# A change to a kernel

A Trainium2 kernel in raw Bass. Each change is traced through the code before it is run; then its result is given, and at the end why.

## The inputs

From the reference program:

~~~python
kernel_name = 'mk_gnn_preln_d4_gnn_r8_d888a6'
~~~

The reference program's inputs, by name, type and shape:

~~~text
x: float32 [6250, 256]
src: int32 [106250]
dst: int32 [106250]
edge_attr_64: float32 [106250, 64]
edge_weight: float32 [106250]
L0_gnn_fw1: float32 [256, 64]
L0_gnn_fb1: float32 [256]
L0_gnn_fw2: float32 [256, 256]
L0_gnn_fb2: float32 [256]
L0_gnn_w1: float32 [256, 256]
L0_gnn_w2: float32 [256, 256]
L0_gnn_b2: float32 [256]
L0_gnn_w3: float32 [256, 256]
L0_gnn_b3: float32 [256]
L1_gnn_W0: float32 [256, 256]
L1_gnn_att_src0: float32 [1, 8, 32]
L1_gnn_att_dst0: float32 [1, 8, 32]
L1_gnn_b0: float32 [256]
L1_gnn_W1: float32 [64, 256]
L1_gnn_att_src1: float32 [1, 1, 64]
L1_gnn_att_dst1: float32 [1, 1, 64]
L1_gnn_b1: float32 [64]
L2_gnn_W: float32 [256, 256]
L2_gnn_b: float32 [256]
L3_gnn_W1: float32 [256, 64]
L3_gnn_b1: float32 [64]
L3_gnn_g1: float32 [64]
L3_gnn_be1: float32 [64]
L3_gnn_W2: float32 [64, 2]
L3_gnn_b2: float32 [2]
L3_gnn_g2: float32 [2]
L3_gnn_be2: float32 [2]
L3_gnn_Wd: float32 [2, 256]
L3_gnn_bd: float32 [256]
~~~

## The kernel

This version passes the check below. Parts that the changes do not touch are left out, as marked.

~~~python
from contextlib import ExitStack, contextmanager
import concourse.bass as bass
from concourse import mybir
F32 = mybir.dt.float32
I32 = mybir.dt.int32
U32 = mybir.dt.uint32
U8 = mybir.dt.uint8
ALU = mybir.AluOpType
ACT = mybir.ActivationFunctionType
AX = mybir.AxisListType
P = 128
N = 6250
# ... lines 13 to 15 left out
PLANES = KH + 1
# ... lines 17 to 21 left out
GT = 4
# ... lines 23 to 26 left out
CN = CT * P
# ... lines 28 to 30 left out
PEEL = 5
PAD_DST = 6300
NW = NP
HEADS = 8
# ... lines 35 to 45 left out
SEG = GT * NB
# ... lines 47 to 81 left out
class Phase:
# ... lines 83 to 93 left out
    def ps(self, name, cols, rows=P):
        return self.stack.enter_context(self.nc.psum_tensor(f"{self.tag}_{name}", [rows, cols], F32))
# ... lines 96 to 144 left out
class Norm:
    def __init__(self, ph, shared, ring=2):
        self.ph, self.nc, self.shared, self.ring = ph, ph.nc, shared, ring
# ... lines 148 to 155 left out
        psT = ph.ps("psT", 2 * CT * D)
# ... lines 157 to 180 left out
    def deviations(self, act, c):
# ... lines 182 to 186 left out
        self.nc.scalar.activation(self.rstd[c.p][:, :], self.std[c.p][:, :], ACT.Exp,
# ... lines 188 to 206 left out
def psum_pair(ph, name):
    ps = ph.ps(name, 2 * CT * D)
    return [ps[:, p * CT * D:(p + 1) * CT * D] for p in range(2)]
def wait_stored(eng, ph, stored, c, each=16):
# ... lines 211 to 231 left out
def constants(nc, dram, sh):
    with Phase(nc, "const") as ph:
# ... lines 234 to 239 left out
        with nc.Block() as block:
# ... lines 241 to 257 left out
            def _(dve):
# ... lines 259 to 262 left out
                nc.vector.tensor_copy(sh["part"][:, :], part_i[:, :])
# ... lines 264 to 270 left out
def embed0(nc, dram, sh, acc):
    with Phase(nc, "n0") as ph:
# ... lines 273 to 288 left out
        with nc.Block() as block:
# ... lines 290 to 316 left out
            def _(dve):
# ... lines 318 to 327 left out
                def step(at):
                    if at(0) and isinstance(at(0).n, int) and at(0).n == 3:
                        penalties()
                    if at(0):
# ... lines 332 to 334 left out
                        if isinstance(c.n, int) and 0 < c.n < PEEL:
                            part = NW // (PEEL - 1)
                            nc.vector.memset(acc[:, :, (c.n - 1) * part:c.n * part], 0.0).then_inc(cleared, 1)
# ... lines 338 to 363 left out
def gather_all(nc, pool, ph, sh, table, rows, idx, used, per, idx_done, gathered):
    def indices(it, q):
        nc.gpsimd.tensor_copy(idx[q][:, :], sh["src_sb"][:, bass.ds(it * SEG, SEG)]).then_inc(idx_done, 1)
# ... lines 367 to 386 left out
def select_group(nc, sel, sh, g):
    col = sh["rel"][:, bass.ds(g * GT, GT)]
    return nc.vector.tensor_tensor(sel, sh["iota"][:, :].unsqueeze(1).to_broadcast([P, GT, P]),
                                   col.unsqueeze(2).to_broadcast([P, GT, P]), ALU.is_equal)
# ... lines 391 to 417 left out
def edges_schnet(nc, dram, sh, acc):
    with Phase(nc, "l0") as ph:
# ... lines 420 to 429 left out
        idx = [ph.sb(f"idx{i}", [P, SEG], I32) for i in range(2)]
# ... lines 431 to 435 left out
        psz = ph.ps("psz", 2 * KH * 512)
        psw = ph.ps("psw", 1024)
        psa = ph.ps("psa", 1024)
        S = ph.sem
# ... lines 440 to 448 left out
        w_done = S("w_done", 4)
# ... lines 450 to 453 left out
        added = S("added", GT)
        ph.begin()
        with nc.Block() as block:
# ... lines 457 to 480 left out
            def _(act):
# ... lines 482 to 485 left out
                with act.Fori(0, ITERS) as it:
                    for b in range(NB):
# ... lines 488 to 501 left out
                        nc.scalar.activation(m[:, :, :], m[:, :, :], ACT.Exp, scale=-1.0).then_inc(exp_done, 1)
# ... lines 503 to 505 left out
            def _(dve):
# ... lines 507 to 531 left out
                def bias(it, b, h):
                    g = it * NB + b
                    dve.wait_ge(w_done, 2 * g + h + 5)
# ... lines 535 to 546 left out
                def add(it, b, bases, t):
# ... lines 548 to 550 left out
                    dve.wait_ge(added, GT * g + t + GT)
                    a = acc[:, :, bass.ds(bases[t], P)]
                    nc.vector.tensor_tensor(a, a, psa[:, t * D:(t + 1) * D].rearrange("p (k r) -> p k r", k=KH),
                                            ALU.add).then_inc(added, 1)
                def softplus(it, b):
                    g = it * NB + b
                    dve.wait_ge(ln_done, g + 1)
                    dve.wait_ge(w_done, 2 * g + 2)
# ... lines 559 to 597 left out
            def _(pe):
# ... lines 599 to 614 left out
                def filters(it, b):
                    g = it * NB + b
                    pe.wait_ge(ssp_done, g + 3)
                    for h in range(2):
# ... lines 619 to 623 left out
                        last.then_inc(w_done, 1)
                def windows(it, b):
                    g = it * NB + b
                    pe.wait_ge(sel_done, g + 1)
                    for h in range(2):
                        pe.wait_ge(msg_done, 2 * g + h + 2 * NB + 1)
                        pe.wait_ge(added, GT * g + 2 * h + 2)
                        for t in (2 * h, 2 * h + 1):
                            for k in range(KH):
                                last = nc.tensor.matmul(psa[:, t * D + k * P:t * D + (k + 1) * P],
# ... lines 634 to 650 left out
def nodes_schnet(nc, dram, sh, acc):
    with Phase(nc, "n1") as ph:
# ... lines 653 to 663 left out
        S = ph.sem
# ... lines 665 to 678 left out
        with nc.Block() as block:
# ... lines 680 to 718 left out
            def _(act):
                act.preload_act_table_set(EXP_LN)
                def step(at):
                    if at(3):
# ... lines 723 to 725 left out
                        att_ps = nm.psT[c.p][:, 0:CT * 2 * HEADS].rearrange("p (t n) -> p t n", n=2 * HEADS)
                        nc.scalar.activation(O[c.p][:, :, D:D + HEADS], att_ps[:, :, 0:HEADS], ACT.Copy)
                        wait_stored(act, ph, a_stored, c)
                        nc.scalar.activation(A[c.p][:, :, :], att_ps, ACT.Copy).then_inc(a_done, 1)
                    if at(2):
                        nm.deviations(act, at(2))
                    if at(0):
# ... lines 733 to 735 left out
                        for k in range(KH):
                            last = nc.scalar.activation(ssp[c.p][:, k, :], psO[c.p][:, k * CN:(k + 1) * CN], ACT.Exp,
# ... lines 738 to 747 left out
            def _(dve):
# ... lines 749 to 757 left out
                def softplus(c):
# ... lines 759 to 762 left out
                    for k in range(KH):
                        part = ssp[c.p][:, k, :]
                        last = nc.vector.scalar_tensor_tensor(out=part, in0=psO[c.p][:, k * CN:(k + 1) * CN],
                                                              scalar=b2[:, k:k + 1], in1=part, op0=ALU.add, op1=ALU.max)
# ... lines 767 to 807 left out
                                                start=(f == 0), stop=(f == KH - 1))
                last.then_inc(watt_mm, 1)
                pe.wait_ge(bias_done, 1)
                pe.wait_ge(watt_done, 1)
                def hidden(c):
                    pe.wait_ge(y_added, c.n + 1)
                    for k in range(KH):
                        for f in range(KH):
                            last = nc.tensor.matmul(psO[c.p][:, k * CN:(k + 1) * CN], w2[:, f, k * P:(k + 1) * P],
                                                    acc[:, f, bass.ds(c.n * CN, CN)],
                                                    start=(f == 0), stop=(f == KH - 1))
                    last.then_inc(z_done, 1)
                def output(c):
                    pe.wait_ge(ssp_done, c.n + 1)
                    pe.wait_ge(o_done, c.n + 1)
                    project(nc, psO[c.p], ssp[c.p], w3).then_inc(y_done, 1)
                def tables(c, ahead):
                    pe.wait_ge(nm.hT_done, c.n + 3)
                    if ahead:
                        pe.wait_ge(ssp_done, ahead.n + 1)
                    for t in range(CT):
                        for k in range(KH):
                            nc.tensor.matmul(nm.psT[c.p][:, t * 2 * HEADS:(t + 1) * 2 * HEADS],
                                             nm.hT[c.p][:, k, t * P:(t + 1) * P], watt[:, k, :],
                                             start=(k == 0), stop=(k == KH - 1))
                    project(nc, psO[c.p], nm.hT[c.p], wg).then_inc(mm_done, 1)
                def step(at):
                    if at(0):
                        hidden(at(0))
                    if at(2):
                        pe.wait_ge(a_done, at(2).n + 1)
                        nm.transpose(pe, at(2))
                    if at(1):
                        output(at(1))
                    if at(2):
                        tables(at(2), at(0))
                staggered(pe, step, 2)
def edges_gat(nc, dram, sh, acc):
    W2 = 2 * HEADS
# ... lines 847 to 852 stand in the diff
        pass_on, pass_back = ph.sb("pass_on", [HEADS, 2, TILES]), ph.sb("pass_back", [HEADS, TILES])
        rows = [ph.sb(f"rows{i}", [P, SEG, DW]) for i in range(RING)]
        sel = [ph.sb(f"sel{i}", [P, SEG, P]) for i in range(2)]
        wx = [ph.sb(f"wx{i}", [P, SEG * WC + P - WC]) for i in range(2)]
        win = [ph.sb(f"win{i}", [P, GT, W2]) for i in range(2 * NB)]
        sel_t = [ph.sb(f"sel_t{i}", [P, RUN]) for i in range(2)]
        rel_b = [ph.sb(f"rel_b{i}", [P, NB * RUN], U8) for i in range(2)]
        minus = ph.sb("minus", [P, 1])
        pen = [ph.sb(f"pen{i}", [P, 2, P]) for i in range(2)]
        scan, full, both = ph.sb("scan", [P, 2, P]), ph.sb("full", [P, 2, P]), ph.sb("both", [P, P])
        tile_of, head_of = ph.sb("tile_of", [P, SEG]), ph.sb("head_of", [P, HEADS])
        head_t = ph.sb("head_t", [HEADS, P])
        minus0 = ph.sb("minus0", [P, 1])
        ends = ph.sb("ends", [P, 2, SEG])
        chain = ph.sb("chain", [HEADS, 2, SEG + 2])
        lanes, into = ph.sb("lanes", [P, 2, SEG]), ph.sb("into", [P, 2])
        logit = ph.sb("logit", [P, 2, SH])
        lrelu = [ph.sb(f"lrelu{i}", [P, 2, SH]) for i in range(2)]
        diff = [ph.sb(f"diff{i}", [P, SH]) for i in range(2)]
        att = [ph.sb(f"att{i}", [P, SH]) for i in range(2)]
# ... lines 873 to 882 stand in the diff
        acc_zero = S("acc_zero")
        loaded, setup, link_p = S("loaded"), S("setup"), S("link_p")
        gathered = [S(f"gathered{i}") for i in range(RING * NB)]
        win_in = [S(f"win_in{i}") for i in range(2 * NB)]
        pen_in = [S(f"pen_in{i}") for i in range(2)]
        rel_in = [S(f"rel_in{i}") for i in range(2)]
        off_done, sel_done = S("off_done"), S("sel_done")
        off_t_done, sel_t_done = S("off_t_done"), S("sel_t_done", 2 * NB)
        exp_in = S("exp_in", 2 * NB)
        att_done = S("att_done", 1)
        val_done = S("val_done", 2)
        scan_done, ends_done, ends_ps = S("scan_done"), S("ends_done"), S("ends_ps")
        first_done, carry_done, carry_ps = S("first_done"), S("carry_done", 1), S("carry_ps", 1)
        lane_done, into_done, full_done, both_done = S("lane_done", 1), S("into_done"), S("full_done"), S("both_done", 2)
        max_ps = S("max_ps", 1)
        sums_done, lrelu_done, logits = S("sums_done"), S("lrelu_done"), S("logits", 2)
        w_done = S("w_done")
        fall_ps, drop_done, alpha_done, scaled = S("fall_ps", 1), S("drop_done"), S("alpha_done"), S("scaled")
# ... lines 901 to 907 stand in the diff
               "prev": spare[0][:, 0:TILES].bitcast(I32), "next": spare[0][:, TILES:2 * TILES].bitcast(I32)}
        by_edge = lambda w: w[:, 0:SEG * WC].rearrange("p (t n) -> p t n", n=WC)
        ph.begin()
        with nc.Block() as block:
            @block.sync
            def _(sp):
                for name, src in (("first", dram["dst_cols"][0:1, :]), ("last", dram["dst_cols"][P - 1:P, :]),
                                  ("prev", dram["prev_cols"][0:1, :]), ("next", dram["next_cols"][P - 1:P, :])):
                    sp.dma_start(row[name][:, :], src.broadcast_to([HEADS, TILES])).then_inc(loaded, 16)
                sp.dma_start(next_c[:, :], dram["next_cols"][:, :]).then_inc(loaded, 16)
                regs = [sp.alloc_register(f"l1_row{t}") for t in range(GT)]
                def windows_of(c, b):
                    g = c.n * NB + b
                    hold(sp, ph, exp_in, g + 1)
                    for t, base in enumerate(window_bases(sp, regs, sh, g)):
                        sp.dma_start(win[c.p * NB + b][:, t, :], dram["att_tab"][bass.ds(base, P), :]
                                     ).then_inc(win_in[c.p * NB + b], 16)
                def step(at):
                    c = at(0)
                    hold(sp, ph, sel_t_done, (c.n + 1) * NB)
                    sp.dma_start(rel_b[c.p][:, :], dram["rel_row"][:, bass.ds(c.n * (NB * RUN), NB * RUN)].broadcast_to([P, NB * RUN])
                                 ).then_inc(rel_in[c.p], 16)
                    hold(sp, ph, both_done, c.n + 1)
                    sp.dma_start(pen[c.p][:, :, :], dram["pen_h"][bass.ds(c.n * SH, SH), :, :]).then_inc(pen_in[c.p], 16)
                    for b in range(NB):
                        windows_of(c, b)
                staggered(sp, step, 0, ITERS, 2)
            @block.gpsimd
            def _(pool):
                for n in range(ITERS):
                    r = n % RING
                    for b in range(NB):
                        pool.wait_ge(win_done, (n * NB + b + 1) * GT)
                        for t in range(GT):
                            j = b * GT + t
                            nc.gpsimd.indirect_dma_start(
                                out=rows[r][:, j, :], out_offset=None, in_=dram["tab1"][:, :],
                                in_offset=bass.IndirectOffsetOnAxis(ap=sh["src_sb"][:, n * SEG + j:n * SEG + j + 1].bitcast(U32),
                                                                    axis=0),
                            ).then_inc(gathered[r * NB + b], 16)
            @block.scalar
            def _(act):
                act.preload_act_table_set(EXP_LN)
                act.wait_ge(setup, 4)
                for k in range(PLANES):
                    last = nc.scalar.activation(acc[:, k, :], sh["iota"][:, 0:1].to_broadcast([P, NW]), ACT.Copy)
                last.then_inc(acc_zero, 1)
                def offset_t(c, b):
                    g = c.n * NB + b
                    if b == 0:
                        act.wait_ge(rel_in[c.p], c.k * 16 + 16)
                    act.wait_ge(exp_in, g + 3 + NB)
                    nc.scalar.activation(sel_t[b % 2][:, :], rel_b[c.p][:, b * RUN:(b + 1) * RUN], ACT.Abs,
                                         bias=minus[:, 0:1]).then_inc(off_t_done, 1)
                def select_t(c, b):
                    act.wait_ge(off_t_done, c.n * NB + b + 1)
                    nc.scalar.activation(sel_t[b % 2][:, :], sel_t[b % 2][:, :], ACT.Relu, scale=-1.0,
                                         bias=1.0).then_inc(sel_t_done, 1)
                def offset(c, b):
                    g = c.n * NB + b
                    act.wait_ge(win_done, (g + 1) * GT + (RING - 2) * NB * GT)
                    for t in range(GT):
                        last = nc.scalar.activation(sel[c.p][:, b * GT + t, :], sh["iota"][:, :], ACT.Abs, scale=-1.0,
                                                    bias=sh["rel"][:, bass.ds(g * GT + t, 1)])
                    last.then_inc(off_done, 1)
                def select(c, b):
                    act.wait_ge(off_done, c.n * NB + b + 1)
                    s = sel[c.p][:, b * GT:(b + 1) * GT, :].rearrange("p t e -> p (t e)")
                    nc.scalar.activation(s, s, ACT.Relu, scale=-1.0, bias=1.0).then_inc(sel_done, 1)
                def copy_att(c):
                    act.wait_ge(exp_in, c.n * NB + 3 * NB)
                    act.wait_ge(logits, c.n + 1)
                    nc.scalar.activation(att[c.p][:, :], att_ps, ACT.Copy).then_inc(att_done, 1)
                def weights(c):
                    act.wait_ge(logits, c.n + 3)
                    nc.scalar.activation(by_edge(wx[c.p])[:, :, 0:HEADS], diff[c.p][:, :].rearrange("p (t h) -> p t h", h=HEADS),
                                         ACT.Exp)
                    nc.scalar.activation(w_ps, diff[c.p][:, :], ACT.Exp).then_inc(w_done, 1)
                def shrink(c):
                    act.wait_ge(fall_ps, c.n + 2)
                    nc.scalar.activation(drop[:, :], psm[0:HEADS, fall_at:fall_at + 1], ACT.Relu,
                                         scale=-1.0).then_inc(drop_done, 1)
                    act.wait_ge(drop_done, c.n + 1)
                    if not (isinstance(c.n, int) and c.n == 0):
                        act.wait_ge(scaled, c.n)
                    act.wait_ge(alpha_ps, c.n + 1)
                    nc.scalar.activation(alpha[:, :], drop[:, :], ACT.Exp, scale=-1.0).then_inc(alpha_done, 1)
                def copy_src(c):
                    for b in range(NB):
                        act.wait_ge(gathered[c.r * NB + b], c.kr * 64 + 64)
                    act.wait_ge(logits, c.n + 1)
                    nc.scalar.activation(src_v[c.p][:, :].rearrange("p (t h) -> p t h", h=HEADS), rows[c.r][:, :, D:DW],
                                         ACT.Copy).then_inc(src_done, 1)
                def step(at):
                    c, m = at(0), at(1)
                    if m:
                        copy_src(m)
                        copy_att(m)
                    for b in range(NB):
                        if c:
                            offset_t(c, b)
                        if m:
                            offset(m, b)
                        if c:
                            select_t(c, b)
                        if m:
                            select(m, b)
                    if m:
                        weights(m)
                        shrink(m)
                in_turns(act, step, 1, ITERS)
            @block.vector
            def _(dve):
                regs = [dve.alloc_register(f"l1_base{t}") for t in range(SEG)]
                ch = Chain(dve, link_p)
                eye = sh["ident"][:, :].rearrange("p (t h) -> p t h", h=HEADS)
                nc.vector.tensor_reduce(tile_of[:, :], eye, AX.X, ALU.add)
                nc.vector.tensor_reduce(head_of[:, :], sh["ident"][:, :].rearrange("p (t h) -> p h t", h=HEADS), AX.X, ALU.add)
                nc.vector.tensor_copy(head_t[:, :].rearrange("h (t k) -> h t k", k=HEADS),
                                      sh["ident"][0:HEADS, 0:HEADS].unsqueeze(1).to_broadcast([HEADS, SEG, HEADS]))
# ... lines 1028 to 1033 left out
                nc.vector.tensor_scalar(minus[:, :], sh["part"][:, :], -1.0, None, ALU.mult)
                nc.vector.tensor_scalar(minus0[:, :], sh["ident"][:, 0:1], -1.0, None, ALU.mult).then_inc(setup, 1)
                for w in wx:
                    last = nc.vector.memset(w[:, :], 0.0)
                ch.link(last)
                for w in wx:
                    last = nc.vector.memset(by_edge(w)[:, :, W2:WC], 1.0)
# ... lines 1041 to 1049 left out
                back = lambda a: a.rearrange("h (n t) -> h n t", t=SEG)
# ... lines 1051 to 1054 left out
                def tile_maxima(c):
# ... lines 1056 to 1058 left out
                    nc.vector.tensor_tensor_scan(scan[:, 0, :], pen[c.p][:, 0, :], val_ps, -BIG, ALU.add, ALU.max)
                    nc.vector.tensor_tensor_scan(scan[:, 1, ::-1], pen[c.p][:, 1, ::-1], val_ps[:, ::-1],
# ... lines 1061 to 1063 left out
                    nc.vector.tensor_tensor(ends[:, :, :], tile_of[:, :].unsqueeze(1).to_broadcast([P, 2, SEG]),
                                            at_ends.unsqueeze(2).to_broadcast([P, 2, SEG]), ALU.mult).then_inc(ends_done, 1)
                def carries(c):
# ... lines 1067 to 1069 left out
                    nc.vector.tensor_copy(chain[:, 0, 0:1], chain[:, 0, SEG:SEG + 1]).then_inc(first_done, 1)
                    dve.wait_ge(first_done, c.n + 1)
                    nc.vector.tensor_tensor_scan(chain[:, 0, 1:SEG + 1], pass_on[:, 0, bass.ds(c.n * SEG, SEG)],
                                                 psm[0:HEADS, ends_at:ends_at + SEG], chain[:, 0, 0:1], ALU.add, ALU.max)
                    nc.vector.tensor_tensor_scan(chain[:, 1, 0:SEG - 1][:, ::-1],
                                                 pass_back[:, bass.ds(c.n * SEG, SEG - 1)],
                                                 psm[0:HEADS, ends_at + SEG + 1:ends_at + 2 * SEG][:, ::-1],
                                                 -BIG, ALU.add, ALU.max).then_inc(carry_done, 1)
                def maxima(c):
                    dve.wait_ge(carry_ps, c.n + 2)
                    nc.vector.tensor_tensor(lanes[:, :, :], tile_of[:, :].unsqueeze(1).to_broadcast([P, 2, SEG]),
                                            psm[:, lanes_at:lanes_at + 2 * SEG].rearrange("p (w t) -> p w t", t=SEG),
                                            ALU.mult).then_inc(lane_done, 1)
                    dve.wait_ge(lane_done, c.n + 2)
                    nc.vector.tensor_reduce(into[:, :], lanes[:, :, :], AX.X, ALU.add).then_inc(into_done, 1)
                    dve.wait_ge(into_done, c.n + 1)
                    nc.vector.tensor_tensor_scan(full[:, 0, :], pen[c.p][:, 0, :], val_ps, into[:, 0:1], ALU.add, ALU.max)
                    nc.vector.tensor_tensor_scan(full[:, 1, ::-1], pen[c.p][:, 1, ::-1], val_ps[:, ::-1],
                                                 into[:, 1:2], ALU.add, ALU.max).then_inc(full_done, 1)
                    dve.wait_ge(full_done, c.n + 1)
                    dve.wait_ge(max_ps, c.n + 1)
                    nc.vector.tensor_tensor(both[:, :], full[:, 0, :], full[:, 1, :], ALU.max).then_inc(both_done, 1)
                def logits_of(c):
                    by_tile = lambda a: a.rearrange("p (t h) -> p t h", h=HEADS)
                    dve.wait_ge(max_ps, c.n + 2)
                    dve.wait_ge(att_done, c.n + 2)
                    nc.vector.tensor_tensor(logit[:, 0, :], src_v[c.p][:, :], att[c.p][:, :], ALU.add)
                    nc.vector.tensor_tensor(logit[:, 1, :], val_ps, att[c.p][:, :], ALU.add).then_inc(sums_done, 1)
                    nc.vector.tensor_tensor(by_edge(wx[c.p])[:, :, HEADS:W2], by_tile(val_ps),
                                            is_last[:, bass.ds(c.n * SEG, SEG)].unsqueeze(2).to_broadcast([P, SEG, HEADS]),
                                            ALU.mult)
                    dve.wait_ge(sums_done, c.n + 1)
                    dve.wait_ge(fall_ps, c.n + 1)
                    nc.vector.scalar_tensor_tensor(out=lrelu[c.p][:, :, :], in0=logit[:, :, :], scalar=0.2,
                                                   in1=logit[:, :, :], op0=ALU.mult, op1=ALU.max).then_inc(lrelu_done, 1)
                    dve.wait_ge(lrelu_done, c.n + 1)
                    nc.vector.tensor_tensor(diff[c.p][:, :], lrelu[c.p][:, 0, :], lrelu[c.p][:, 1, :],
                                            ALU.subtract).then_inc(logits, 1)
                def message(c, b):
                    part = slice(b * GT, (b + 1) * GT)
                    m = rows[c.r][:, part, 0:D].rearrange("p t (h n) -> p t h n", n=HID)
                    w = w_ps.rearrange("p (t h) -> p t h", h=HEADS)[:, part, :]
                    nc.vector.tensor_tensor(m, m, w.unsqueeze(3).to_broadcast([P, GT, HEADS, HID]),
                                            ALU.mult).then_inc(msg_done, 1)
                def bases_of(c):
                    dve.load(regs, sh["dst_sb"][0:1, bass.ds(c.n * SEG, SEG)])
                    return [dve.snap(r, min_val=0, max_val=PAD_DST) for r in regs]
                def add(c, b, all_bases, rescale=False):
                    g = c.n * NB + b
                    bases = all_bases[b * GT:(b + 1) * GT]
                    if rescale and isinstance(c.n, int) and c.n == 0:
# ... lines 1121 to 1127 stand in the diff
                        nc.vector.tensor_tensor(a, a, alpha[:, :], ALU.mult).then_inc(scaled, 1)
# ... lines 1129 to 1137 stand in the diff
                    if m:
                        tile_maxima(m)
                    if a:
                        message(a, 1)
                        bases = bases_of(a)
                        add(a, 0, bases, True)
                    if m:
                        carries(m)
                    if a:
                        message(a, 2)
                        add(a, 1, bases)
                    if m:
                        maxima(m)
                    if a:
                        message(a, 3)
                    if m:
                        logits_of(m)
                    if a:
                        add(a, 2, bases)
                    if m:
                        dve.wait_ge(w_done, m.n + 1)
                        message(m, 0)
                    if a:
                        add(a, 3, bases)
                in_turns(dve, step, 2, ITERS)
            @block.tensor
            def _(pe):
                pe.wait_ge(setup, 1)
                def values(c):
                    pe.wait_ge(src_done, c.n + 1)
                    pe.wait_ge(logits, c.n + 2)
                    nc.tensor.transpose(val_ps, src_v[c.p][:, :], sh["ident"][:, :]).then_inc(val_done, 1)
                def tile_ends(c):
                    pe.wait_ge(ends_done, c.n + 1)
                    if not (isinstance(c.n, int) and c.n == 0):
                        pe.wait_ge(scaled, c.n)
                    pe.wait_ge(carry_done, c.n + 1)
                    nc.tensor.matmul(psm[0:HEADS, ends_at:ends_at + 2 * SEG], head_of[:, :],
                                     ends[:, :, :].rearrange("p w t -> p (w t)"), start=True, stop=True).then_inc(ends_ps, 1)
                def carry_lanes(c):
                    pe.wait_ge(carry_done, c.n + 2)
                    pe.wait_ge(lane_done, c.n + 1)
                    nc.tensor.matmul(psm[:, lanes_at:lanes_at + 2 * SEG].rearrange("p (w t) -> p w t", t=SEG), head_t[:, :],
                                     chain[:, :, 0:SEG], start=True, stop=True).then_inc(carry_ps, 1)
                def edge_maxima(c):
                    pe.wait_ge(both_done, c.n + 3)
                    nc.tensor.transpose(val_ps, both[:, :], sh["ident"][:, :]).then_inc(max_ps, 1)
                def falls(c):
                    pe.wait_ge(lrelu_done, c.n + 1)
                    if not (isinstance(c.n, int) and c.n == 0):
                        pe.wait_ge(drop_done, c.n)
                    out = psm[0:HEADS, fall_at:fall_at + 1]
                    nc.tensor.matmul(out, lrelu[1 - c.p][:, 1, (SEG - 1) * HEADS:SH], sh["ident"][:, P - 1:P],
                                     start=True, stop=False)
                    nc.tensor.matmul(out, lrelu[c.p][:, 1, 0:HEADS], minus0[:, :], start=False, stop=True).then_inc(fall_ps, 1)
                def spread(c):
                    pe.wait_ge(alpha_done, c.n + 1)
                    if not (isinstance(c.n, int) and c.n == 0):
                        pe.wait_ge(scaled, c.n)
                    for k in range(KH):
                        last = nc.tensor.matmul(psm[:, spread_at + k:spread_at + k + 1], feat_t[:, k, :], alpha[:, :],
                                                start=True, stop=True)
                    last.then_inc(alpha_ps, 1)
                def expand(c, b):
                    g = c.n * NB + b
                    pe.wait_ge(sel_t_done, g + 1 + 2 * NB)
                    pe.wait_ge(win_in[c.p * NB + b], c.k * 64 + 64)
                    if b == 0:
                        pe.wait_ge(att_done, c.n + 1)
                    for t in range(GT):
                        col = (b * GT + t) * HEADS
                        last = nc.tensor.matmul(att_ps[:, col:col + HEADS], sel_t[b % 2][:, t * P:(t + 1) * P],
                                                win[c.p * NB + b][:, t, HEADS:W2], start=True, stop=True)
                    last.then_inc(exp_in, 1)
                def windows(c, b):
                    g = c.n * NB + b
                    pe.wait_ge(sel_done, g + 1)
                    pe.wait_ge(msg_done, g + 1)
                    for t in range(GT):
# ... lines 1217 to 1223 stand in the diff
                def step(at):
                    c, m, a = at(0), at(1), at(2)
                    if c:
                        expand(c, 0)
                    if m:
                        tile_ends(m)
                    if a:
                        windows(a, 1)
                    if c:
                        expand(c, 1)
                    if m:
                        carry_lanes(m)
                    if a:
                        windows(a, 2)
                    if c:
# ... lines 1239 to 1247 stand in the diff
                        spread(m)
                    if c:
                        values(c)
                    if m:
                        windows(m, 0)
                in_turns(pe, step, 2, ITERS)
def nodes_gat(nc, dram, sh, acc):
    W2 = 2 * HEADS
    DEEP = 3
    with Phase(nc, "n2") as ph:
        w, mean_b = ph.sb("w", [P, KH, D]), ph.sb("mean_b", [P, D])
        X, H, neg, O = (pair_of(ph, n, [P, CT, D]) for n in ("X", "H", "neg", "O"))
        hT = pair_of(ph, "hT", [P, KH, CN])
        att = pair_of(ph, "att", [P, CT, W2])
        both_l, both_w = (pair_of(ph, n, [P, 2, CT, HEADS]) for n in ("both_l", "both_w"))
        top, den = (pair_of(ph, n, [P, CT, HEADS]) for n in ("top", "den"))
        agg = ph.sb("agg", [P, CT * HEADS, HID])
        stats, mv = pair_of(ph, "stats", [P, CT, 6]), pair_of(ph, "mv", [P, CT, 2])
        std, rstd, shift = (pair_of(ph, n, [P, CT]) for n in ("std", "rstd", "shift"))
        ps = ph.ps("psU", DEEP * CT * D)
        psU = [ps[:, r * CT * D:(r + 1) * CT * D] for r in range(DEEP)]
        psd = ph.ps("psd", 1024)
        dd_of = lambda n: psd[:, n % 2 * 512:n % 2 * 512 + CT * W2].rearrange("p (t n) -> p t n", n=W2)
        S = ph.sem
        w_in = S("w_in")
        att_in, h_in, x_in, x_stored, o_stored = ([S(f"{n}{p}") for p in range(2)]
                                                  for n in ("att_in", "h_in", "x_in", "x_stored", "o_stored"))
        back_done, link_l, l_done, w_done = S("back_done"), S("link_l"), S("l_done"), S("w_done")
        link_w, share_done, link_h, h_done = S("link_w"), S("share_done"), S("link_h"), S("h_done")
        neg_done, exp_done, link_x, x_done = S("neg_done"), S("exp_done"), S("link_x"), S("x_done")
        stats_done, mv_done, log_done, std_done = S("stats_done"), S("mv_done"), S("log_done"), S("std_done")
        shift_done, norm_done, xT_done, hT_done = S("shift_done"), S("norm_done"), S("xT_done"), S("hT_done")
        mm_done, o_done = S("mm_done"), S("o_done")
        deg_out = S("deg_out")
        def unrolled(step):
            for s in range(CHUNKS + 2):
                step(*(s - j if 0 <= s - j < CHUNKS else None for j in range(3)))
        def after(eng, sem, n):
# ... lines 1286 to 1288 left out
        with nc.Block() as block:
# ... lines 1290 to 1321 left out
            def _(act):
                act.preload_act_table_set(EXP_LN)
                def weights(n):
                    act.wait_ge(l_done, n + 1)
                    after(act, h_done, n - 1)
                    nc.scalar.activation(both_w[n % 2][:, :, :, :], both_l[n % 2][:, :, :, :], ACT.Exp).then_inc(w_done, 1)
# ... lines 1328 to 1331 left out
                def exponential(n):
                    act.wait_ge(neg_done, n + 1)
                    nc.scalar.activation(neg[n % 2][:, :, :], neg[n % 2][:, :, :], ACT.Exp, scale=-1.0).then_inc(exp_done, 1)
                def deviations(n):
# ... lines 1336 to 1340 left out
                    nc.scalar.activation(rstd[n % 2][:, :], std[n % 2][:, :], ACT.Exp, scale=-0.5).then_inc(std_done, 1)
# ... lines 1342 to 1368 left out
            def _(dve):
# ... lines 1370 to 1383 left out
                def shares(n):
                    ch = Chain(dve, link_w, n * 3)
                    w, d, dd = both_w[n % 2], den[n % 2], dd_of(n)
                    dve.wait_ge(w_done, n + 1)
# ... lines 1388 to 1454 left out
            def _(pe):
                pe.wait_ge(w_in, 32)
                def sums(n):
# ... lines 1458 to 1460 left out
                    for t in range(CT):
                        for k in range(KH):
                            col = t * D + k * P
                            nc.tensor.transpose(out[:, col:col + P], acc[:, k, n * CN + t * P:n * CN + (t + 1) * P],
# ... lines 1465 to 1489 left out
def edges_rows(nc, dram, sh, tag, table, width, acc, deep, degree):
# ... lines 1491 to 1500 left out
    with Phase(nc, tag) as ph:
# ... lines 1502 to 1508 left out
        psa = ph.ps("psa", deep * GT * wide)
        iota_ps = ph.ps("iota_ps", 512)[:, 0:P]
        S = ph.sem
# ... lines 1512 to 1518 left out
        added = S("added", deep * GT)
        by_tile = lambda g: psa[:, g % deep * GT * wide:(g % deep + 1) * GT * wide].rearrange("p (t n) -> p t n", n=wide)
# ... lines 1521 to 1539 left out
        with nc.Block() as block:
# ... lines 1541 to 1547 left out
            def _(act):
# ... lines 1549 to 1553 left out
                for c in range(CHUNKS):
                    act.wait_ge(spread, c + 1)
                    nc.scalar.activation(dinv_r[:, c * CN:(c + 1) * CN], psa[0:H3, (1 + c % 2) * CN:(2 + c % 2) * CN],
# ... lines 1557 to 1569 left out
            def _(dve):
                regs = [dve.alloc_register(f"{tag}_base{t}") for t in range(GT)]
                def select(g):
                    dve.wait_ge(win_done, g + 1)
                    col = sh["rel"][:, g * GT:(g + 1) * GT]
                    nc.vector.tensor_tensor(sel[g % ROWS][:, :, :], iota_ps.unsqueeze(1).to_broadcast([P, GT, P]),
                                            col.unsqueeze(2).to_broadcast([P, GT, P]), ALU.is_equal).then_inc(sel_done, 1)
                def add(g):
                    bases = window_bases(dve, regs, sh, g)
                    dve.wait_ge(win_done, g + ROWS + 1)
                    for t in range(GT):
                        dve.wait_ge(added, GT * (g + deep) + t)
# ... lines 1582 to 1587 left out
                        nc.vector.tensor_tensor(a, a, p, ALU.add).then_inc(added, 1)
                def degrees():
                    ch = Chain(dve, cols_done)
                    nc.vector.tensor_scalar(upto[:, :], sh["iota"][:, :], sh["part"][:, 0:1], None, ALU.is_ge).then_inc(cols_in, 1)
# ... lines 1592 to 1599 left out
                    ch.link(nc.vector.tensor_tensor_scan(upper[:, :], sh["ones"][:, 0:NT], psa[:, NT:2 * NT], -1.0,
                                                         ALU.mult, ALU.add))
                    ch.link(nc.vector.tensor_tensor(upper[:, :], upper[:, :], psa[:, NT:2 * NT], ALU.subtract))
                    ch.link(nc.vector.tensor_tensor(ends[:, :], upper[:, :], psa[:, 0:NT], ALU.add))
# ... lines 1604 to 1616 left out
            def _(pe):
                pe.wait_ge(cols_in, 1)
                pe.wait_ge(deg_in, 16)
                nc.tensor.matmul(psa[:, 0:NT], upto[:, :], deg_c[:, :], start=True, stop=True)
                nc.tensor.matmul(psa[:, NT:2 * NT], sh["ones"][:, :], deg_c[:, :], start=True, stop=True).then_inc(counted, 1)
                pe.wait_ge(cols_in, 2)
                for c in range(CHUNKS):
                    if c >= 2:
                        pe.wait_ge(roots, c - 1)
                    for t in range(CT):
                        at = (1 + c % 2) * CN + t * P
                        last = nc.tensor.matmul(psa[0:H3, at:at + P], dinv_c[:, c * CT + t:c * CT + t + 1].to_broadcast([P, H3]),
# ... lines 1629 to 1632 left out
                for g in range(GROUPS):
# ... lines 1634 to 1639 left out
                    pe.wait_ge(added, GT * (g + 1))
# ... lines 1641 to 1646 left out
def edges_gcn(nc, dram, sh, acc, keep, one, cont):
    DEEP, BUFS = 5, 3
# ... lines 1649 to 1651 left out
    SPANS = [-(-(-(-N // P) - j) // MIX) for j in range(MIX)]
# ... lines 1653 to 1662 left out
    with Phase(nc, "l3") as ph:
# ... lines 1664 to 1674 left out
        part = [ph.sb(f"part{i}", [P, SPANS[0], H3]) for i in range(2)]
        own = [[ph.sb(f"own{h}{q}", [P, H3]) for q in range(2)] for h in range(2)]
        src_r = ph.sb("src_r", [1, 2, 2, P], I32)
        psa = ph.ps("psa", DEEP * GT * P)
        consts = ph.ps("consts", 512)
        iota_ps, at_ps = consts[:, 0:P], consts[:, P:P + MIX]
        found = ph.ps("found", 1024)
        S = ph.sem
# ... lines 1683 to 1692 left out
        added = S("added", DEEP * GT)
        by_tile = lambda g: psa[:, g % DEEP * GT * P:(g % DEEP + 1) * GT * P].rearrange("p (t n) -> p t n", n=P)
# ... lines 1695 to 1714 left out
        with nc.Block() as block_:
# ... lines 1716 to 1776 left out
            def _(dve):
                regs = [dve.alloc_register(f"l3_base{t}") for t in range(GT)]
                def select(g):
                    dve.wait_ge(win_done, g + 1)
                    col = sh["rel"][:, g * GT:(g + 1) * GT]
                    nc.vector.tensor_tensor(sel[g % ROWS][:, :, :], iota_ps.unsqueeze(1).to_broadcast([P, GT, P]),
                                            col.unsqueeze(2).to_broadcast([P, GT, P]), ALU.is_equal).then_inc(sel_done, 1)
                def add(g):
                    bases = window_bases(dve, regs, sh, g)
                    dve.wait_ge(win_done, g + ROWS + 1)
                    for t in range(GT):
                        dve.wait_ge(added, GT * (g + DEEP) + t)
                        a = acc[:, bass.ds(bases[t], P)]
                        nc.vector.tensor_tensor(a, a, by_tile(g)[0:H3, t, :], ALU.add).then_inc(added, 1)
# ... lines 1791 to 1798 left out
                def choose(n):
# ... lines 1800 to 1802 left out
                    nc.vector.scalar_tensor_tensor(out=part[n % 2][:, :, :],
# ... lines 1804 to 1808 left out
                    nc.vector.tensor_reduce(rows[g % ROWS][:, GT - 1, :], part[n % 2][:, :, :].rearrange("p h n -> p n h"),
# ... lines 1810 to 1839 left out
                nc.vector.scalar_tensor_tensor(out=at_ps, in0=sh["iota"][:, 0:MIX], scalar=float(P),
                                               in1=sh["part"][:, 0:1].to_broadcast([P, MIX]),
# ... lines 1842 to 1857 left out
            def _(pe):
# ... lines 1859 to 1868 left out
                for g in range(GROUPS):
# ... lines 1870 to 1879 left out
                    pe.wait_ge(added, GT * (g + 1))
# ... lines 1881 to 1884 left out
def nodes_mean(nc, dram, sh, acc, acc3, inv, dinv_c):
    DEEP = 4
    with Phase(nc, "n3") as ph:
# ... lines 1888 to 1893 left out
        ps = ph.ps("psU", DEEP * CT * D)
        psU = [ps[:, r * CT * D:(r + 1) * CT * D] for r in range(DEEP)]
        S = ph.sem
# ... lines 1897 to 1910 left out
        with nc.Block() as block:
# ... lines 1912 to 1935 left out
            def _(act):
# ... lines 1937 to 1954 left out
                def deviations(n):
# ... lines 1956 to 1961 left out
                    nc.scalar.activation(rstd[n % 2][:, :], std[n % 2][:, :], ACT.Exp, scale=-0.5).then_inc(std_done, 1)
# ... lines 1963 to 2014 left out
            def _(pe):
                pe.wait_ge(w_in, 16)
                def back(n):
                    after(pe, copied, n - DEEP + 1)
                    for t in range(CT):
                        for k in range(KH):
                            col = t * D + k * P
                            last = nc.tensor.transpose(psU[n % DEEP][:, col:col + P], acc[:, k, n * CN + t * P:n * CN + (t + 1) * P],
# ... lines 2023 to 2068 left out
def nodes_gcn(nc, dram, sh, dinv, acc3, acc4):
    with Phase(nc, "n4") as ph:
# ... lines 2071 to 2075 left out
        ps = ph.ps("ps", 1024)
        HC = CN // 2
        S = ph.sem
# ... lines 2079 to 2083 left out
        with nc.Block() as block:
# ... lines 2085 to 2100 left out
            def _(dve):
# ... lines 2102 to 2105 left out
                with dve.Fori(0, CHUNKS) as c:
                    for h in range(2):
                        dve.wait_ge(mm_done, c * 2 + h + 3)
                        col = bass.ds(c * CN + h * HC, HC)
                        nc.vector.tensor_tensor(acc4[:, col], ps[0:OC, h * 512:h * 512 + HC], dinv[0:OC, col],
                                                ALU.mult).then_inc(o_done, 1)
            @block.tensor
            def _(pe):
                pe.wait_ge(w_in, 64)
                with pe.Fori(0, CHUNKS) as c:
                    for h in range(2):
                        hold(pe, ph, h_done, c * 2 + h + 1)
                        hold(pe, ph, o_done, c * 2 + h + 1)
                        nc.tensor.matmul(ps[0:OC, h * 512:h * 512 + HC], w2[:, :], hid[h][:, :],
                                         start=True, stop=True).then_inc(mm_done, 1)
def edges_pairs(nc, dram, sh, acc4, last_edge, has, dinv_c, keep, one, cont):
    W = NT * OC
    SP_N = SEG * P
    BUFS = 4
    with Phase(nc, "l4") as ph:
# ... lines 2126 to 2149 left out
        psv = ph.ps("psv", QUADS * RUN)
        psg = ph.ps("psg", NB * RUN)
        S = ph.sem
# ... lines 2153 to 2166 left out
        with nc.Block() as block:
# ... lines 2168 to 2207 left out
            def _(act):
# ... lines 2209 to 2233 left out
                nc.scalar.activation(rstd[:, :], var[:, :], ACT.Exp, scale=-0.5).then_inc(std_done, 1)
# ... lines 2235 to 2239 left out
            def _(dve):
                ch = Chain(dve, link)
                nc.vector.tensor_scalar(minus[:, :], sh["part"][:, :], -1.0, None, ALU.mult).then_inc(setup, 1)
# ... lines 2243 to 2250 left out
                def one_hot(q, turn):
# ... lines 2252 to 2255 left out
                    nc.vector.tensor_scalar(hot[b][:, :], lo_b[q][:, b * RUN:(b + 1) * RUN], sh["part"][:, 0:1], None,
# ... lines 2257 to 2304 left out
                ch.link(nc.vector.tensor_scalar(valid[:, full:full + 1, :], sh["part"][:, 0:1].unsqueeze(2).to_broadcast([P, 1, OC]),
# ... lines 2306 to 2413 left out
def bass_gnn_stack(nc, dram):
    with ExitStack() as ctx:
        def keep(name, shape, dtype=F32):
            return ctx.enter_context(nc.sbuf_tensor(name, shape, dtype))
        sh = {"ident": keep("ident", [P, P]), "iota": keep("iota", [P, P]), "ones": keep("ones", [P, P]),
              "eps": keep("eps", [P, 1]), "part": keep("part", [P, 1]), "pair": keep("pair", [P, 1]), "src_sb": keep("src_sb", [P, TILES], I32),
# ... lines 2420 to 2425 left out
        with nc.sbuf_tensor("acc1", [P, PLANES, NW], F32) as acc:
# ... lines 2427 to 2487 left out
~~~

## The check

Each version is built for the chip and then run in the instruction-level simulator with its race detector on. The run must end, and the outputs must be finite and agree with the reference within bounds. A version can fail by a data race, a semaphore race, a deadlock, NaN or inf, wrong values, a read of memory that it has not written, or a refusal by the build. The simulator fills memory that was never written with NaN and refuses most reads of bytes that still belong to an earlier tile.

## Change 1, to the kernel above

~~~diff
--- before.py
+++ after.py
@@ -847,6 +847,7 @@
     WC = W2 + 1
     DW = D + HEADS
     SH = SEG * HEADS
+    DEEP = 2
     with Phase(nc, "l1") as ph:
         next_c = ph.sb("next_c", [P, TILES], I32)
         is_last = ph.sb("is_last", [P, TILES])
@@ -873,10 +874,11 @@
         src_v = [ph.sb(f"src_v{i}", [P, SH]) for i in range(2)]
         drop, alpha = ph.sb("drop", [HEADS, 1]), ph.sb("alpha", [HEADS, 1])
         feat_t = ph.sb("feat_t", [HEADS, KH, P])
-        att_ps = ph.ps("att_ps", 512)[:, 0:SH]
-        psm = ph.ps("psm", 512)
-        val_ps, w_ps = ph.ps("val_ps", 512)[:, 0:SH], ph.ps("w_ps", 512)[:, 0:SH]
-        psa = ph.ps("psa", GT * 512)
+        steps_ps, terms_ps = ph.ps("steps_ps", 512), ph.ps("terms_ps", 512)
+        att_ps, psm = steps_ps[:, 0:SH], steps_ps[:, SH:2 * SH]
+        val_ps, w_ps = terms_ps[:, 0:SH], terms_ps[:, SH:2 * SH]
+        psa = ph.ps("psa", DEEP * GT * PLANES * P)
+        plane_at = lambda b, t, k: (((b % DEEP) * GT + t) * PLANES + k) * P
         ends_at, lanes_at, fall_at = 0, 2 * SEG, 4 * SEG
         spread_at = fall_at + 1
         S = ph.sem
@@ -901,7 +903,7 @@
         alpha_ps, src_done = S("alpha_ps", 1), S("src_done")
         msg_done = S("msg_done")
         win_done = S("win_done", RING * NB * GT)
-        added = S("added", GT)
+        added = S("added", DEEP * GT)
         spare = [s[0:HEADS, :, :].rearrange("h t e -> h (t e)") for s in sel]
         one = spare[1][:, 0:TILES]
         row = {"first": ph.sb("row_first", [HEADS, TILES], I32), "last": spare[1][:, TILES:2 * TILES].bitcast(I32),
@@ -1121,7 +1123,7 @@
                         dve.wait_ge(acc_zero, 1)
                     if rescale:
                         dve.wait_ge(alpha_ps, c.n + 2)
-                        dve.wait_ge(added, GT * (g + 1))
+                        dve.wait_ge(added, GT * (g + DEEP))
                         a = acc[:, 0:KH, bass.ds(bases[0], 1)]
                         nc.vector.tensor_tensor(a, a, psm[:, spread_at:spread_at + KH].unsqueeze(2), ALU.mult)
                         a = acc[0:HEADS, KH, bass.ds(bases[0], 1)]
@@ -1129,9 +1131,9 @@
                         dve.wait_ge(scaled, c.n + 1)
                     for t in range(GT):
                         dve.wait_ge(win_done, (g + RING * NB) * GT + t + 1)
-                        dve.wait_ge(added, (g + 1) * GT + t)
+                        dve.wait_ge(added, (g + DEEP) * GT + t)
                         a = acc[:, :, bass.ds(bases[t], P)]
-                        part = psa[:, t * 512:t * 512 + PLANES * P].rearrange("p (k c) -> p k c", c=P)
+                        part = psa[:, plane_at(b, t, 0):plane_at(b, t, PLANES)].rearrange("p (k c) -> p k c", c=P)
                         nc.vector.tensor_tensor(a, a, part, ALU.add).then_inc(added, 1)
                 def step(at):
                     c, m, a = at(0), at(1), at(2)
@@ -1217,7 +1219,7 @@
                         j = b * GT + t
                         pe.wait_ge(added, g * GT + t + 1)
                         for k in range(PLANES):
-                            col = t * 512 + k * P
+                            col = plane_at(b, t, k)
                             left = rows[c.r][:, j, k * P:(k + 1) * P] if k < KH else wx[c.p][:, j * WC:j * WC + P]
                             last = nc.tensor.matmul(psa[:, col:col + P], left, sel[c.p][:, j, :], start=True, stop=True)
                         last.then_inc(win_done, 1)
@@ -1239,9 +1241,10 @@
                         expand(c, 2)
                     if m:
                         edge_maxima(m)
-                        falls(m)
                     if a:
                         windows(a, 3)
+                    if m:
+                        falls(m)
                     if c:
                         expand(c, 3)
                     if m:
~~~

### Trace

1. The hunks in order.
 - `DEEP = 2` is added in `edges_gat`.
 - `att_ps` and `psm` become columns 0:SH and SH:2*SH of one 512-column tensor `steps_ps`. `val_ps` and `w_ps` become the same two ranges of `terms_ps`. `psa` becomes `DEEP * GT * PLANES * P` columns, and `plane_at` gives its columns.
 - `added` starts at DEEP*GT instead of GT.
 - The rescale wait becomes `GT * (g + DEEP)`.
 - The per-tile wait becomes `(g + DEEP) * GT + t`, and `part` is read through `plane_at(b, t, ...)`.
 - `windows` on the tensor engine writes at `plane_at(b, t, k)`.
 - `falls(m)` moves from before `windows(a, 3)` to after it.

2. Sizes. GT is 4. The index `b` runs over 0 to 3 and `gathered` counts 64 per group, so NB is 4 and SEG is 16. With HEADS 8, SH is 128, which agrees with the 128-row transpose into `val_ps`. The line that sets KH is left out. The old slot of 512 columns per tile held PLANES*P, which limits PLANES to 4. D is eight heads of HID and is cut into KH planes of 128; KH = 2 and PLANES = 3 are the likely values. `psa` then has 2*4*3*128 = 3072 columns, six banks, and with `steps_ps` and `terms_ps` that is eight banks, the full PSUM. Before it was four plus four. Space closes at this size.

3. Does any matmul cross a bank? Each output in `psa` is 128 columns at a multiple of 128, so it stays inside a 512-column bank. The vector engine reads `part` over 384 columns: tile 1 of slot 0 is 384:768, over banks 0 and 1 of `psa`. The Trainium skill's page "Advanced Engine Details and Errata" says an instruction may read several PSUM banks. The operand is legal.

4. Slot rotation. The slot is `b % 2`, and g = 4*c.n + b has the same parity, so groups alternate. The writer of group g, tile t waits for `added` at 4g+t+1; starting from 8, this means 4g+t-7 real additions. For g=0 and g=1 the wait passes at once (largest value 8). For g=2, t=0 the value is 9: one real addition, tile 0 of group 0, which owned that slot. For g=3, t=3 it is 16: eight additions, tile 3 of group 1. A last group follows the same arithmetic. The bytes are protected.

5. The adder waits for `(g+2)*4+t`, meaning 4g+t real additions, the same real count as the old `(g+1)*4+t` from start 4. The rescale wait likewise means 4g. After the start value, only the vector engine increments `added`, so no competing increment appears.

6. Does moving `falls` make a cycle? `windows(a, 3)` needs `msg_done` from `message(a, 3)`, which the vector engine issues before `logits_of(m)`, and additions from group (a,1), issued before that too. `logits_of(m)` needs `max_ps`, whose `edge_maxima(m)` still precedes `windows(a, 3)`. `falls(m)` then needs `lrelu_done` from `logits_of(m)`. `shrink` takes `fall_ps` and gives `alpha_done`, which `spread(m)` needs later. `windows(m, 0)` needs additions from (a,2), issued before `message(m, 0)`. No cycle closes on the printed lines.

7. Are two engines kept out of one `psa` bank? Before, tile t owned bank t. Now tile 0 is columns 0:384 and plane 0 of tile 1 is 384:512, both in the first bank. The last matmul of tile 0 increments `win_done`; the vector engine waits for tile 0's count only and reads bank 0. The tensor engine goes on to tile 1, whose wait `added >= g*GT + t + 1` concerns the tile eight back. For g=0 it wants 2 and the semaphore starts at 8. Thus a matmul into 384:512 and the read of 0:384 have no order between them. Different bytes, same bank and all quadrants.

8. Does that matter? The Trainium skill's PSUM page says a tensor-engine write and a vector-engine read of one bank and quadrant at the same time raise `PSUM_COLLISION`, even at disjoint columns, and that the guard must be by bank. The check counts a PSUM bank conflict as a data race.

9. `steps_ps`. `tile_ends(m)` writes `psm`, and `carries(m)` has the vector engine read `psm[0:HEADS, ends_at:...]`. The tensor engine meanwhile issues `expand(c, 1)` into `att_ps`, waiting only for `sel_t_done` and `win_in`. Neither depends on `carry_done`. `carry_lanes(m)` comes after and does wait, but `expand(c, 1)` is before it. `expand(c, 2)` can equally overlap the lanes read in `maxima(m)`. These overlap in partitions 0 to 7, one quadrant, one bank.

10. `terms_ps`. `logits` at m.n+3 releases `weights(m)`, whose activation writes `w_ps`. `values(c)` with c.n = m.n+1 waits for `logits` at c.n+2 = m.n+3, the same increment, plus `src_done`, and transposes into `val_ps`. `spread(m)` stands before it on the tensor queue, behind `alpha_done`, which comes from `shrink(m)` after `weights(m)` on the scalar engine; that orders the `w_ps` write first. The suspicion against the scalar write closes. The vector engine's `message(m, 0)` to `message(m, 3)` reads `w_ps`, however, and `values(c)` waits for no `msg_done` of m. `windows(m, 0)`, which does wait, follows `values(c)`. That pair is unordered in one bank.

11. Does the passing code order accesses by bank rather than by bytes? `tile_ends` writes columns 0:32 and waits for `scaled`, whose guarded read is at column 65 and on: disjoint bytes in one bank, so that wait serves the bank alone. The old separate 512-column tensors gave the other four streams their own banks.

12. Weighing. Byte protection, counts, bank space and order on the queues hold. Three bank sharings lack an order, and the first to be met is likely `expand(c, 1)` against the read in `carries`, or `psa` tile 1 against tile 0's addition. Each recurs every iteration with no closing wait. Values would otherwise come out right, so the forecast is a reported race over PSUM banks.

Verdict before the run: it fails with a data race (chance of passing: 9 in 100).

### Result

The version failed with a data race.

~~~text
PsumBankConflict: PSUM bank conflict (core 0): PE WRITE(l1_steps_ps) and the earlier DVE READ(l1_steps_ps) both use PSUM bank 0, partitions 0-31, and nothing orders them: the earlier instruction is DVE instruction #3176 and engine PE is only synchronized with DVE instructions through #3173.
Prior Instruction I-8868 : DVE TensorScalarPtr out=[dt.float32@l1_chain_set+32:[[36, 8], [-1, 15]]] in=[dt.float32@l1_pass_back_set:[[832, 8], [1, 15]], -100000000000000000000000000000000000000, dt.float32@l1_steps_ps_set+159:[[512, 8], [-1, 15]]] op0=AluOpType.add reverse0=False op1=AluOpType.max reverse1=False apply_transpose=False is_tensor_scalar_addr=False is_scalar_tensor_tensor=True is_tensor_tensor_scan=True negate_second_output=False  update:S[l1_carry_done]++1
Current Instruction I-11520 :  PE Matmult wait:S[l1_win_in5]>=64 out=[dt.float32@l1_steps_ps_set+32:[[512, 128], [1, 8]]] in=[dt.float32@l1_win5_set+8:[[64, 128], [1, 8]], dt.float32@l1_sel_t1_set:[[512, 128], [1, 128]]] start_tensor_calc=True stop_tensor_calc=True tile_size=(128, 128) tile_position=(0, 0) 
~~~

## Trying a fix

Step 9 found it: the earlier read at `l1_steps_ps_set+159` is the backward scan of `carries`, and the later write at `+32` is `expand(c, 1)`, tile 0. Steps 7 and 10 name the same slip in `psa` and `terms_ps`; all three lack order by bank.

~~~diff
--- before.py
+++ after.py
@@ -876,6 +876,6 @@
         feat_t = ph.sb("feat_t", [HEADS, KH, P])
         steps_ps, terms_ps = ph.ps("steps_ps", 512), ph.ps("terms_ps", 512)
-        att_ps, psm = steps_ps[:, 0:SH], steps_ps[:, SH:2 * SH]
-        val_ps, w_ps = terms_ps[:, 0:SH], terms_ps[:, SH:2 * SH]
+        att_ps = steps_ps[:, 0:SH]
+        val_ps, psm = terms_ps[:, 0:SH], terms_ps[:, SH:2 * SH]
         psa = ph.ps("psa", DEEP * GT * PLANES * P)
         plane_at = lambda b, t, k: (((b % DEEP) * GT + t) * PLANES + k) * P
@@ -984,6 +984,5 @@
                     act.wait_ge(logits, c.n + 3)
                     nc.scalar.activation(by_edge(wx[c.p])[:, :, 0:HEADS], diff[c.p][:, :].rearrange("p (t h) -> p t h", h=HEADS),
-                                         ACT.Exp)
-                    nc.scalar.activation(w_ps, diff[c.p][:, :], ACT.Exp).then_inc(w_done, 1)
+                                         ACT.Exp).then_inc(w_done, 1)
                 def shrink(c):
                     act.wait_ge(fall_ps, c.n + 2)
@@ -1111,5 +1110,5 @@
                     part = slice(b * GT, (b + 1) * GT)
                     m = rows[c.r][:, part, 0:D].rearrange("p t (h n) -> p t h n", n=HID)
-                    w = w_ps.rearrange("p (t h) -> p t h", h=HEADS)[:, part, :]
+                    w = by_edge(wx[c.p])[:, part, 0:HEADS]
                     nc.vector.tensor_tensor(m, m, w.unsqueeze(3).to_broadcast([P, GT, HEADS, HID]),
                                             ALU.mult).then_inc(msg_done, 1)
@@ -1131,5 +1130,5 @@
                         dve.wait_ge(scaled, c.n + 1)
                     for t in range(GT):
-                        dve.wait_ge(win_done, (g + RING * NB) * GT + t + 1)
+                        dve.wait_ge(win_done, (g + RING * NB + 1) * GT)
                         dve.wait_ge(added, (g + DEEP) * GT + t)
                         a = acc[:, :, bass.ds(bases[t], P)]
@@ -1218,5 +1217,5 @@
                     for t in range(GT):
                         j = b * GT + t
-                        pe.wait_ge(added, g * GT + t + 1)
+                        pe.wait_ge(added, (g + 1) * GT)
                         for k in range(PLANES):
                             col = plane_at(b, t, k)
~~~

`att_ps` gets its own bank. `val_ps` and `psm` share one, where the printed hand-offs alternate the engines. `message` takes the same weights from `wx`, so `w_ps` goes. Whole-group waits guard each three-bank `psa` slot; additions of group g-2 precede the messages needed, so no cycle appears. Eight banks still suffice. Risks are a left-out use of `w_ps`, a left-out wait in `tile_maxima` or `carries`, and the strided `wx` operand. Chance of passing: 85 in 100.

The patched version passed the check.

The run confirms that the five edits pass together; the patched version was not run on a chip. The patch cures the fault: `att_ps` stands alone, and the weights come from `wx`. It gives up `w_ps` and the overlap of matmuls and additions inside one group. The group waits order somewhat more than the banks need: tile 0 needs only tile 1's matmuls too. The `psa` and `w_ps` edits were not tested alone.

## Why change 1 failed

The rule that decides the case is by bank and quadrant, not by bytes; it stands in the Trainium skill's "PSUM — Partial Sum Buffer". Before the change, separate 512-column tensors for `att_ps` and `psm` kept the matmuls of `expand` out of the bank that `carries` reads, so no wait was needed between them; the change put both into one bank and added no wait.

A chip would be harmed if the two overlap in time: that page reports `PSUM_COLLISION` and mostly wrong data for the colliding reader, even at disjoint columns.

The trace in hindsight. The forecast was right. Step 9 decided it, and step 12 named its first pair first, with the `psa` pair as the alternative. One detail in step 9 is false: "These overlap in partitions 0 to 7". That holds for the `carries` read, but `maxima` reads `psm[:, lanes_at:lanes_at + 2 * SEG]`, all 128 partitions, so four quadrants. Step 10 is too wide: only `message(m, 0)` is unordered with `values(c)`. `message(m, 1)` to `message(m, 3)` follow `tile_maxima(c)` on the vector queue, and its read of `val_ps` must come after `values(c)`, by a wait on left-out lines. The result settles step 9's first pair. The faults of step 7 (`psa` tile 1 against tile 0's addition) and step 10 (`w_ps` beside `val_ps`) are not named by the message and were not run apart. The patched version has neither: each `psa` slot is guarded as a whole, and `w_ps` is gone. Step 2 took KH = 2 as likely, its line being left out.

To carry over. When PSUM tensors or tiles come to share a bank, list every read and write of each part by engine and quadrant, and check that any two accesses by different engines to a common quadrant are ordered, directly or through other waits, even at disjoint columns and even if both are reads; a wait later on the queue does not cover an earlier matmul.
